# A change to a kernel

A Trainium2 kernel in raw Bass. Each change is traced through the code before it is run; then its result is given, and at the end why.

## The inputs

From the reference program:

~~~python
kernel_name = 'mk_adaln_ffn_d1_seqx_r4_e36ea9'
~~~

The reference program's inputs, by name, type and shape:

~~~text
x: float32 [2, 1024, 256]
cond_512: float32 [2, 128]
L0_cond_W_dec: float32 [128, 7710]
L0_cond_b_dec: float32 [7710]
L0_cond_V: float32 [30, 256]
L0_ffn_w1: float32 [1024, 256]
L0_ffn_w2: float32 [256, 1024]
~~~

## The kernel

This version passes the check below.

~~~python
import concourse.bass as bass
from concourse import mybir
from contextlib import ExitStack
FP32 = mybir.dt.float32
BF16 = mybir.dt.bfloat16
I16 = mybir.dt.int16
ALU = mybir.AluOpType
ACT = mybir.ActivationFunctionType
AXX = mybir.AxisListType.X
P = 128
OFFSET = 16384.0
MAGIC = 1.5 * 2 ** 23 + OFFSET
EPS = 1e-5
QMAX = 127.0
RANKS = 30
BANK_RANKS = 15
LOAD_RANKS = ((0, 8), (8, 15), (15, 23), (23, 30))
def adaln_ffn(nc, x, x_tr, small, w_dec, b_dec, w1_tr, w2_tr, out):
    B, S, D = x.shape
    TPB = S // P
    NT = B * TPB
    DC = D // P
    K = RANKS
    H = w1_tr.shape[2]
    HC = H // P
    HALF = H // 2
    NP = NT // 2
    NQD = NT // 4
    assert B == 2 and D == 2 * P and H == 8 * P and NT == 16
    BLOCKS = 4
    BN = BANK_RANKS * 32
    LOADS = DC * len(LOAD_RANKS)
    LAG = 4
    x_v = x.rearrange("b (p t) c -> p b t c", t=TPB)
    out_v = out.rearrange("b (p t) c -> p b t c", t=TPB)
    ctx = ExitStack()
    with ctx:
        def sb(name, shape, dt=FP32):
            return ctx.enter_context(nc.sbuf_tensor(name, shape, dt))
        def pb(name, shape, dt=FP32):
            return ctx.enter_context(nc.psum_tensor(name, shape, dt))
        def sem(name):
            return ctx.enter_context(nc.semaphore(name))
        x_sb = sb("x_sb", [P, B, TPB, D])
        x_t = sb("x_t", [P, NT, DC, P])
        w_dec_sb = [sb(f"w_dec_sb{n}", [P, BLOCKS, 32 * (k1 - k0)]) for n, (k0, k1) in enumerate(LOAD_RANKS * DC)]
        b_dec_sb = sb("b_dec_sb", [P, DC, 2, BN])
        small_sb = sb("small_sb", [P, small.shape[1]])
        u_sb = sb("u_sb", [P, DC, K, 32])
        u_last = sb("u_last", [P, B])
        warm = sb("warm", [P, 1])
        warm_h = sb("warm_h", [P, 512], BF16)
        ident = sb("ident", [P, P])
        ident_h = sb("ident_h", [P, P], BF16)
        ones = sb("ones", [P, P])
        w1_sb = sb("w1_sb", [P, DC, H])
        w2_sb = sb("w2_sb", [P, HC, D])
        w1_r = sb("w1_r", [P, DC, H])
        w2_r = sb("w2_r", [P, HC, D])
        w1_n = sb("w1_n", [P, DC, H], BF16)
        w2_n = sb("w2_n", [P, HC, D], BF16)
        w1_t = sb("w1_t", [P, DC, H], BF16)
        w2_t = sb("w2_t", [P, HC, D], BF16)
        w_abs = sb("w_abs", [P, H])
        w1_sum = sb("w1_sum", [P, 2])
        w2_sum = sb("w2_sum", [P, 2])
        s1 = sb("s1", [P, 2])
        s2 = sb("s2", [P, 2])
        z_t = [sb(f"z_t{k}", [P, P]) for k in range(2)]
        y_q = [sb(f"y_q{k}", [P, 2, D]) for k in range(2)]
        yq_h = [sb(f"yq_h{k}", [P, 2, D], BF16) for k in range(2)]
        yq_t = sb("yq_t", [P, NP, 2, DC, P], BF16)
        y_max = sb("y_max", [P, NP, 2])
        y_inv = sb("y_inv", [P, NP, 2])
        y_rcp = sb("y_rcp", [P, NP, 2])
        c1 = sb("c1", [P, NP, 2])
        NH, NQ, NB, NO = 4, 3, 3, 2
        h_sb = [sb(f"h_sb{k}", [P, H]) for k in range(NH)]
        h_q = [sb(f"h_q{k}", [P, H]) for k in range(NQ)]
        hq_h = [sb(f"hq_h{k}", [P, H], BF16) for k in range(NB)]
        hq_t = [sb(f"hq_t{k}", [P, HC, P], BF16) for k in range(LAG)]
        h_max = sb("h_max", [P, NT])
        h_inv = sb("h_inv", [P, NT])
        h_rcp = sb("h_rcp", [P, NT])
        c2 = sb("c2", [P, NT])
        last_max = sb("last_max", [P, 2])
        o_sb = [sb(f"o_sb{k}", [P, 2, D]) for k in range(NO)]
        mu = small_sb[:, 0:32]
        w_dec_last = small_sb[:, 32:32 + P]
        b_dec_last = small_sb[:, 32 + P:33 + P]
        v_sb = small_sb[:, 33 + P:33 + P + D]
        ps_h = [pb(f"ps_h{k}", [P, 2, 512]) for k in range(2)]
        ps_y = pb("ps_y", [P, 2, 512])
        ps_o = pb("ps_o", [P, 512])
        ps_z = pb("ps_z", [P, 512])
        def low_half(t):
            return t.bitcast(BF16).rearrange("p (n two) -> p n two", two=2)[:, :, 0]
        def bf16_blocks(bank, n):
            return bank[:, 0:n * P // 2].bitcast(BF16).rearrange("p (c q) -> p c q", c=n)
        yq_low = [low_half(y_q[k][:, :, :].rearrange("p t c -> p (t c)")) for k in range(2)]
        hq_low = [low_half(h_q[k][:, :]) for k in range(NQ)]
        ps_u = [ps_y, ps_h[1]]
        ps_ulast = ps_h[0][:, 0, 0:B]
        ps_idle = ps_h[0][:, 1, :]
        ps_sum = ps_z[:, D:D + 1]
        ps_yqt = [bf16_blocks(ps_o, DC), bf16_blocks(ps_z, DC), bf16_blocks(ps_o, 2 * DC)]
        y_of = [ps_h[1] if p == 1 else ps_y for p in range(NP)]
        ps_hqt = {NT - 2: [bf16_blocks(ps_z, HC // 2), bf16_blocks(ps_y[:, 1, :], HC // 2)],
                  NT - 1: [bf16_blocks(ps_h[0][:, half, :], HC // 2) for half in range(2)]}
        o_of = [ps_o[:, 0:D]] * (NT - 3) + [ps_y[:, 0, 0:D], ps_o[:, 0:D], ps_z[:, 0:D]]
        s_small = sem("small_loaded")
        s_wdec = [sem(f"w_dec_loaded{n}") for n in range(LOADS)]
        s_bdec = sem("b_dec_loaded")
        s_w1 = [sem(f"w1_loaded{a}") for a in range(DC)]
        s_w2 = [sem(f"w2_loaded{n}") for n in range(2)]
        s_xt = [sem(f"x_tr_loaded{n}") for n in range(4)]
        s_x = [sem(f"x_loaded{n}") for n in range(3)]
        s_warm = sem("warm_zeroed")
        s_warmh = sem("warm_h_zeroed")
        s_ident0 = sem("ident_zeroed")
        s_ident = sem("ident_ready")
        s_identh = sem("ident_bf16_ready")
        s_ones = sem("ones_ready")
        s_psz = sem("ps_z_zeroed")
        s_u = sem("u_product")
        s_usb = sem("u_ready")
        s_ulast = sem("u_bias_row_product")
        s_ulastc = sem("u_bias_row_ready")
        s_w1sum = sem("w1_magnitudes_summed")
        s_w2sum = sem("w2_magnitudes_summed")
        s_wtot = sem("weight_magnitudes_totalled")
        s_s1 = sem("w1_scale_ready")
        s_s2 = sem("w2_scale_ready")
        s_w1r = [sem(f"w1_rounded{a}") for a in range(DC)]
        s_w1n = [sem(f"w1_narrowed{a}") for a in range(DC)]
        s_w1q = [sem(f"w1_ready{a}") for a in range(DC)]
        s_w2r = [sem(f"w2_rounded{n}") for n in range(2)]
        s_w2n = [sem(f"w2_narrowed{n}") for n in range(2)]
        s_w2q = [sem(f"w2_ready{n}") for n in range(2)]
        z_done = sem("z_done")
        z_copied = sem("z_copied")
        y_done = sem("y_pair_done")
        y_max_ready = sem("y_max_ready")
        y_inv_ready = sem("y_inv_ready")
        y_rcp_ready = sem("y_rcp_ready")
        c1_ready = sem("c1_ready")
        yq_ready = sem("yq_ready")
        yqh_ready = sem("yq_bf16_ready")
        yqt_done = sem("first_quad_yq_transposed")
        yqt_copied = sem("first_quad_yqt_copied")
        yqt_landed = [sem(f"yqt_landed{k}") for k in range(2)]
        mm1_done = sem("mm1_done")
        gelu_done = sem("gelu_done")
        h_max_ready = sem("h_max_ready")
        h_inv_ready = sem("h_inv_ready")
        h_rcp_ready = sem("h_rcp_ready")
        c2_ready = sem("c2_ready")
        hq_ready = sem("hq_ready")
        hqh_first = sem("hq_bf16_first_half_ready")
        hqh_second = sem("hq_bf16_second_half_ready")
        hqt_landed = [sem(f"hqt_landed{k}") for k in range(LAG)]
        mm2_done = sem("mm2_done")
        out_ready = sem("out_ready")
        hqt14_done = sem("tile14_hqt_half_done")
        hqt14_copied = [sem(f"tile14_hqt_copied{n}") for n in range(2)]
        last_mm1 = sem("last_mm1_first_half_done")
        last_gelu = [sem(f"last_gelu_done{n}") for n in range(2)]
        last_max_ready = sem("last_h_half_maximum")
        last_hq = [sem(f"last_hq_ready{n}") for n in range(2)]
        last_hqt = sem("last_hqt_half_done")
        last_hqt_copied = [sem(f"last_hqt_copied{n}") for n in range(2)]
        store_done = [sem(f"store_done{k}") for k in range(NO)]
        def place(n):
            return n // TPB, n % TPB
        def pair_in(j, lead):
            n = j + lead
            return n // 2 if n % 2 == 0 and 3 <= n // 2 < NP else None
        Y, YQ = 5, 4
        def quad_in(j):
            n = j + Y + 1
            return n // 4 if n % 4 == 0 and 2 <= n // 4 < NQD else None
        def yqt_count(p):
            return 16 * (p // 2)
        block = ctx.enter_context(nc.Block())
        @block.sync
        def _(sp):
            starts = [0]
            for n in range(LOADS):
                k0, k1 = LOAD_RANKS[n % len(LOAD_RANKS)]
                starts.append(starts[-1] + BLOCKS * 32 * (k1 - k0))
            def load_wdec(n):
                sp.dma_start(w_dec_sb[n][:, :, :].rearrange("p q n -> p (q n)"), w_dec[:, starts[n]:starts[n + 1]]).then_inc(s_wdec[n], 16)
            def load_xt(n0, n1, done):
                sp.dma_start(x_t[:, n0:n1, :, :], x_tr[:, n0:n1, :, :]).then_inc(done, 16)
            def load_x(b, t0, t1, done):
                sp.dma_start(x_sb[:, b, t0:t1, :], x_v[:, b, t0:t1, :]).then_inc(done, 16)
            def transpose_yq(p):
                sp.wait_ge(yqh_ready, p - 1)
                sp.dma_start_transpose(yq_t[:, p, :, :, :].rearrange("p t c q -> p (t c) q"),
                                       yq_h[p % 2][:, :, :].rearrange("p t c -> p (t c)")).then_inc(yqt_landed[p % 2], 16)
            def transpose_hq(n):
                sp.wait_ge(hqh_first, n + 1)
                sp.wait_ge(hqh_second, n + 1)
                if n >= LAG:
                    sp.wait_ge(mm2_done, n - LAG + 1)
                sp.dma_start_transpose(hq_t[n % LAG][:, :, :], hq_h[n % NB][:, :]).then_inc(hqt_landed[n % LAG], 16)
            def store(n0, n1):
                b, t = place(n0)
                p, i = n0 // 2, n0 % 2
                sp.wait_ge(out_ready, n1)
                sp.dma_start(out_v[:, b, t:t + n1 - n0, :], o_sb[p % NO][:, i:i + n1 - n0, :]).then_inc(store_done[p % NO], 16)
            for a in range(DC):
                sp.dma_start(w1_sb[:, a, :], w1_tr[:, a, :]).then_inc(s_w1[a], 16)
            for n in range(LOADS - 1):
                load_wdec(n)
            load_xt(0, 2, s_xt[0])
            load_wdec(LOADS - 1)
            load_xt(2, 4, s_xt[1])
            for n in range(2):
                part = slice(n * HC // 2, (n + 1) * HC // 2)
                sp.dma_start(w2_sb[:, part, :], w2_tr[:, part, :]).then_inc(s_w2[n], 16)
            load_xt(4, 8, s_xt[2])
            load_xt(8, NT, s_xt[3])
            load_x(0, 0, TPB, s_x[0])
            for n in range(NT - 2):
                if n % 2 == 0 and (n + YQ) // 2 < NP:
                    transpose_yq((n + YQ) // 2)
                if n % 2 == 0 and n >= LAG:
                    store(n - LAG, n - LAG + 2)
                transpose_hq(n)
                if n == 1:
                    load_x(1, 0, TPB // 2, s_x[1])
                if n == 3:
                    load_x(1, TPB // 2, TPB, s_x[2])
            store(NT - 6, NT - 4)
            store(NT - 4, NT - 2)
            store(NT - 2, NT - 1)
            store(NT - 1, NT)
            for k in range(NO):
                sp.wait_ge(store_done[k], 16 * (NP // NO + (1 if k == (NP - 1) % NO else 0)))
        @block.gpsimd
        def _(pool):
            pool.memset(warm_h[:, :], 0.0).then_inc(s_warmh, 1)
            pool.memset(ones[:, :], 1.0).then_inc(s_ones, 1)
            pool.memset(warm[:, :], 0.0).then_inc(s_warm, 1)
            pool.memset(ident[:, :], 0.0).then_inc(s_ident0, 1)
            pool.wait_ge(s_ident0, 1)
            pool.affine_select(out=ident[:, :], in_=ident[:, :], compare_op=ALU.not_equal, fill=1.0, base=0,
                               pattern=[[-1, P]], channel_multiplier=1).then_inc(s_ident, 1)
            pool.wait_ge(s_ident, 1)
            pool.tensor_copy(ident_h[:, :], ident[:, :]).then_inc(s_identh, 1)
            def scale_y(p):
                pool.wait_ge(y_inv_ready, p + 1)
                if p == 0:
                    pool.wait_ge(s_s1, 1)
                pool.tensor_scalar(c1[:, p, :], y_inv[:, p, :], s1[:, 0:1], None, ALU.mult).then_inc(c1_ready, 1)
            def narrow_y(p):
                pool.wait_ge(yq_ready, 2 * p + 2)
                if p >= 4:
                    pool.wait_ge(yqt_landed[p % 2], yqt_count(p - 2))
                pool.tensor_scalar(yq_h[p % 2][:, :, :].rearrange("p t c -> p (t c)"),
                                   y_q[p % 2][:, :, :].rearrange("p t c -> p (t c)"), 1.0, -MAGIC,
                                   ALU.mult, ALU.add).then_inc(yqh_ready, 1)
            def round_w2(n):
                part = slice(n * HC // 2, (n + 1) * HC // 2)
                pool.wait_ge(s_s2, 2)
                pool.tensor_scalar(w2_r[:, part, :].rearrange("p t c -> p (t c)"), w2_sb[:, part, :].rearrange("p t c -> p (t c)"),
                                   s2[:, 1:2], MAGIC, ALU.mult, ALU.add).then_inc(s_w2r[n], 1)
            def scale_h(n):
                pool.wait_ge(h_inv_ready, n + 1)
                if n == 0:
                    pool.wait_ge(s_s2, 1)
                pool.tensor_tensor(c2[:, n:n + 1], h_inv[:, n:n + 1], s2[:, 0:1], ALU.mult).then_inc(c2_ready, 1)
            def quantise_h(n):
                pool.wait_ge(h_rcp_ready, n + 1)
                if n >= NQ:
                    pool.wait_ge(hqh_first, n - NQ + 1)
                    pool.wait_ge(hqh_second, n - NQ + 1)
                pool.tensor_scalar(h_q[n % NQ][:, :], h_sb[n % NH][:, :], h_rcp[:, n:n + 1], MAGIC,
                                   ALU.mult, ALU.add).then_inc(hq_ready, 1)
            def narrow_h(n):
                pool.wait_ge(hq_ready, n + 1)
                if n >= NB:
                    pool.wait_ge(hqt_landed[(n - NB) % LAG], 16 * ((n - NB) // LAG + 1))
                pool.tensor_scalar(hq_h[n % NB][:, HALF:], h_q[n % NQ][:, HALF:], 1.0, -MAGIC,
                                   ALU.mult, ALU.add).then_inc(hqh_second, 1)
            scale_y(0)
            scale_y(1)
            round_w2(0)
            scale_y(2)
            narrow_y(2)
            for j in range(NT - 1):
                p = pair_in(j, YQ)
                if p is not None:
                    scale_y(p)
                    narrow_y(p)
                quantise_h(j)
                if j < NT - 2:
                    narrow_h(j)
                scale_h(j)
            scale_h(NT - 1)
        @block.tensor
        def _(pe):
            def transpose_half(dst, src):
                return nc.tensor.transpose(dst, src, ident_h[:, :])
            def keep_warm(n):
                for _ in range(n):
                    nc.tensor.matmul(ps_idle, warm_h[:, 0:P], warm_h[:, :], start=True, stop=True)
            def product_b(a, h):
                if (a, h) == (0, 0):
                    pe.wait_ge(s_bdec, 16)
                    pe.wait_ge(s_ones, 1)
                for q in range(BLOCKS):
                    nc.tensor.matmul(ps_u[a][32 * q:32 * q + 32, h, 0:BN], ones[32 * q:32 * q + 1, 0:32],
                                     b_dec_sb[32 * q:32 * q + 1, a, h, :], start=True, stop=False)
            def product_u(n):
                a, h = n // 4, n % 4 // 2
                k0, k1 = (32 * (k - h * BANK_RANKS) for k in LOAD_RANKS[n % 4])
                pe.wait_ge(s_wdec[n], 16)
                for q in range(BLOCKS):
                    last = nc.tensor.matmul(ps_u[a][32 * q:32 * q + 32, h, k0:k1], mu, w_dec_sb[n][:, q, :],
                                            start=False, stop=(n % 2 == 1))
                last.then_inc(s_u, 1)
            def product_ulast():
                nc.tensor.matmul(ps_ulast, w_dec_last, mu[:, 0:B], start=True, stop=True).then_inc(s_ulast, 1)
            def total(part):
                for n in range(2):
                    last = nc.tensor.matmul(ps_sum, ones[:, :], part[:, n:n + 1], start=(n == 0), stop=(n == 1))
                last.then_inc(s_wtot, 1)
            def product_z(q, halves=range(DC)):
                for a in halves:
                    for i in range(4):
                        n = 4 * q + i
                        if q == 0 and a == 0 and i % 2 == 0:
                            pe.wait_ge(s_xt[i // 2], 16)
                        last = nc.tensor.matmul(ps_z[32 * i:32 * i + K, 0:P], u_sb[:, a, :, place(n)[0]], x_t[:, n, a, :],
                                                start=(a == 0), stop=(a == DC - 1))
                if DC - 1 in halves:
                    last.then_inc(z_done, 1)
            def product_y(p):
                pe.wait_ge(z_copied, p // 2 + 1)
                if p >= 2:
                    pe.wait_ge(yq_ready, 2 * p if p > 2 else 2)
                for i in range(2):
                    r = 32 * (2 * (p % 2) + i)
                    last = nc.tensor.matmul(y_of[p][:, i, 0:D], z_t[p // 2 % 2][r:r + K, :], v_sb[r:r + K, :], start=True, stop=True)
                last.then_inc(y_done, 1)
            def transpose_yq(n):
                pe.wait_ge(yq_ready, (1, 2, 4)[n])
                i0, i1 = ((0, 1), (1, 2), (0, 2))[n]
                for c in range(DC * i0, DC * i1):
                    last = transpose_half(ps_yqt[n][:, c - DC * i0, :], yq_low[n // 2][:, c * P:(c + 1) * P])
                last.then_inc(yqt_done, 1)
            def product_1(n):
                k, p = n % 2, n // 2
                if n < 3:
                    pe.wait_ge(yqt_copied, n + 1)
                elif n >= 4 and n % 2 == 0:
                    pe.wait_ge(yqt_landed[p % 2], yqt_count(p))
                if n == 1:
                    pe.wait_ge(yq_ready, 4)
                if n >= 2:
                    pe.wait_ge(gelu_done, n - 1)
                for half in range(2):
                    for c in range(DC):
                        last = nc.tensor.matmul(ps_h[k][:, half, :], yq_t[:, p, n % 2, c, :],
                                                w1_t[:, c, half * HALF:(half + 1) * HALF],
                                                start=(c == 0), stop=(c == DC - 1))
                    if n == NT - 1 and half == 0:
                        last.then_inc(last_mm1, 1)
                last.then_inc(mm1_done, 1)
            def product_2(n):
                k = n % LAG
                if n < NT - 2:
                    pe.wait_ge(hqt_landed[k], 16 * (n // LAG + 1))
                for half in range(2):
                    if n == 0:
                        pe.wait_ge(s_w2q[half], 1)
                    if n >= NT - 2:
                        pe.wait_ge((hqt14_copied, last_hqt_copied)[n - NT + 2][half], 1)
                if 1 <= n < NT - 3:
                    pe.wait_ge(out_ready, n)
                if n == NT - 2:
                    pe.wait_ge(out_ready, NT - 3)
                for t in range(HC):
                    last = nc.tensor.matmul(o_of[n], hq_t[k][:, t, :], w2_t[:, t, :], start=(t == 0), stop=(t == HC - 1))
                last.then_inc(mm2_done, 1)
            def transpose_14(half):
                if half == 0:
                    pe.wait_ge(hq_ready, NT - 1)
                for t in range(HC // 2):
                    c = half * HC // 2 + t
                    last = transpose_half(ps_hqt[NT - 2][half][:, t, :], hq_low[(NT - 2) % NQ][:, c * P:(c + 1) * P])
                last.then_inc(hqt14_done, 1)
            def transpose_last(half):
                pe.wait_ge(last_hq[half], 1)
                for t in range(HC // 2):
                    c = half * HC // 2 + t
                    last = transpose_half(ps_hqt[NT - 1][half][:, t, :], hq_low[(NT - 1) % NQ][:, c * P:(c + 1) * P])
                last.then_inc(last_hqt, 1)
            pe.wait_ge(s_warmh, 1)
            keep_warm(7)
            product_b(0, 0)
            pe.wait_ge(s_small, 16)
            product_ulast()
            product_b(0, 1)
            keep_warm(4)
            pe.wait_ge(s_psz, 1)
            pe.wait_ge(s_w1sum, 2)
            total(w1_sum)
            product_b(1, 0)
            product_u(0)
            keep_warm(2)
            product_u(1)
            product_b(1, 1)
            keep_warm(1)
            product_u(2)
            keep_warm(3)
            product_u(3)
            keep_warm(3)
            product_u(4)
            keep_warm(3)
            product_u(5)
            keep_warm(3)
            product_u(6)
            keep_warm(2)
            pe.wait_ge(s_s1, 1)
            product_u(7)
            pe.wait_ge(s_usb, 2)
            product_z(0, (0,))
            keep_warm(2)
            pe.wait_ge(s_usb, 4)
            product_z(0, (1,))
            keep_warm(1)
            product_y(0)
            product_y(1)
            keep_warm(4)
            pe.wait_ge(s_identh, 1)
            transpose_yq(0)
            transpose_yq(1)
            keep_warm(1)
            pe.wait_ge(s_ulastc, 1)
            for a in range(DC):
                pe.wait_ge(s_w1q[a], 1)
            product_1(0)
            pe.wait_ge(yqt_copied, 2)
            pe.wait_ge(s_xt[2], 16)
            product_z(1)
            transpose_yq(2)
            product_y(2)
            pe.wait_ge(s_w2sum, 2)
            total(w2_sum)
            product_1(1)
            product_y(3)
            for j in range(2, NT):
                product_1(j)
                q = quad_in(j)
                if q is not None:
                    if q == 2:
                        pe.wait_ge(s_xt[3], 16)
                        pe.wait_ge(s_s2, 1)
                    product_z(q)
                p = pair_in(j, Y)
                if p is not None:
                    product_y(p)
                if j >= LAG:
                    product_2(j - LAG)
            product_2(NT - 4)
            for half in range(2):
                transpose_14(half)
            for half in range(2):
                transpose_last(half)
            for n in range(NT - 3, NT):
                product_2(n)
        @block.scalar
        def _(act):
            def copy_q(dst, src):
                return nc.scalar.activation(dst, src.bitcast(I16), ACT.Copy, bias=-OFFSET)
            def magnitudes(w_half, part, done):
                nc.scalar.activation(w_abs[:, :], w_half, ACT.Abs, accum_out=part).then_inc(done, 1)
            def round_w(dst, src, scale, done):
                nc.scalar.activation(dst, src, ACT.Copy, bias=MAGIC, scale=scale).then_inc(done, 1)
            def quantise_y(p):
                act.wait_ge(y_rcp_ready, p + 1)
                if p >= 4:
                    act.wait_ge(yqh_ready, p - 3)
                elif p >= 2:
                    act.wait_ge(yqt_done, p)
                for i in range(2):
                    nc.scalar.activation(y_q[p % 2][:, i, :], y_of[p][:, i, 0:D], ACT.Copy,
                                         bias=MAGIC, scale=y_rcp[:, p, i:i + 1]).then_inc(yq_ready, 1)
            def gelu(n):
                k = n % NH
                act.wait_ge(mm1_done, n + 1)
                act.wait_ge(c1_ready, n // 2 + 1)
                if n >= NH:
                    act.wait_ge(hq_ready, n - NH + 1)
                nc.scalar.activation(h_sb[k][:, :], ps_h[n % 2][:, :, :].rearrange("p a n -> p (a n)"), ACT.Gelu,
                                     scale=c1[:, n // 2, n % 2:n % 2 + 1]).then_inc(gelu_done, 1)
            def narrow_h(n):
                act.wait_ge(hq_ready, n + 1)
                if n >= NB:
                    act.wait_ge(hqt_landed[(n - NB) % LAG], 16 * ((n - NB) // LAG + 1))
                nc.scalar.activation(hq_h[n % NB][:, 0:HALF], h_q[n % NQ][:, 0:HALF], ACT.Copy,
                                     bias=-MAGIC).then_inc(hqh_first, 1)
            act.dma_start(small_sb[:, :], small).then_inc(s_small, 16)
            act.dma_start(b_dec_sb[0:P:32, :, :, :].rearrange("q a h n -> q (a h n)"), b_dec).then_inc(s_bdec, 16)
            act.wait_ge(s_warm, 1)
            nc.scalar.activation(warm[:, :], warm[:, :], ACT.Gelu)
            act.wait_ge(s_w1[0], 16)
            magnitudes(w1_sb[:, 0, :], w1_sum[:, 0:1], s_w1sum)
            act.wait_ge(s_s1, 2)
            for a in range(DC):
                round_w(w1_r[:, a, :], w1_sb[:, a, :], s1[:, 1:2], s_w1r[a])
            quantise_y(0)
            act.wait_ge(s_w1sum, 2)
            act.wait_ge(s_w2[0], 16)
            magnitudes(w2_sb[:, 0:HC // 2, :].rearrange("p t c -> p (t c)"), w2_sum[:, 0:1], s_w2sum)
            quantise_y(1)
            gelu(0)
            quantise_y(2)
            gelu(1)
            act.wait_ge(s_s2, 2)
            round_w(w2_r[:, HC // 2:, :].rearrange("p t c -> p (t c)"), w2_sb[:, HC // 2:, :].rearrange("p t c -> p (t c)"),
                    s2[:, 1:2], s_w2r[1])
            for j in range(2, NT - 1):
                narrow_h(j - 2)
                gelu(j)
                if j == 2:
                    act.wait_ge(s_w2r[0], 1)
                    nc.scalar.activation(w2_n[:, 0:HC // 2, :].rearrange("p t c -> p (t c)"),
                                         w2_r[:, 0:HC // 2, :].rearrange("p t c -> p (t c)"), ACT.Copy,
                                         bias=-MAGIC).then_inc(s_w2n[0], 1)
                p = pair_in(j, YQ)
                if p is not None:
                    quantise_y(p)
            narrow_h(NT - 3)
            k = (NT - 1) % NH
            for half in range(2):
                act.wait_ge((last_mm1, mm1_done)[half], (1, NT)[half])
                act.wait_ge(hq_ready, NT - NH)
                nc.scalar.activation(h_sb[k][:, half * HALF:(half + 1) * HALF], ps_h[1][:, half, :], ACT.Gelu,
                                     scale=c1[:, NP - 1, 1:2]).then_inc(last_gelu[half], 1)
            act.wait_ge(hqt14_done, 1)
            act.wait_ge(mm2_done, NT - 2 - LAG + 1)
            copy_q(hq_t[(NT - 2) % LAG][:, 0:HC // 2, :], ps_hqt[NT - 2][0]).then_inc(hqt14_copied[0], 1)
            act.wait_ge(h_rcp_ready, NT)
            act.wait_ge(hqh_second, NT - NQ)
            nc.scalar.activation(h_q[(NT - 1) % NQ][:, HALF:], h_sb[k][:, HALF:H], ACT.Copy, bias=MAGIC,
                                 scale=h_rcp[:, NT - 1:NT]).then_inc(last_hq[1], 1)
            act.wait_ge(last_hqt, 2)
            act.wait_ge(mm2_done, NT - 1 - LAG + 1)
            copy_q(hq_t[(NT - 1) % LAG][:, HC // 2:, :], ps_hqt[NT - 1][1]).then_inc(last_hqt_copied[1], 1)
        @block.vector
        def _(dve):
            def copy_q(dst, src):
                return nc.vector.tensor_scalar(dst, src.bitcast(I16), -OFFSET, None, ALU.add)
            def magnitudes(w_half, part, done):
                nc.vector.tensor_reduce(part, w_half, AXX, ALU.add, apply_absolute_value=True).then_inc(done, 1)
            def scales(s, n, ready):
                dve.wait_ge(s_wtot, n)
                nc.vector.tensor_scalar(s[:, 0:1], ps_sum, 1.0 / (H * D), EPS, ALU.mult, ALU.max).then_inc(ready, 1)
                dve.wait_ge(ready, 1)
                nc.vector.reciprocal(s[:, 1:2], s[:, 0:1]).then_inc(ready, 1)
            def narrow_w(dst, src, ready, done):
                dve.wait_ge(ready, 1)
                nc.vector.tensor_scalar(dst, src, -MAGIC, None, ALU.add).then_inc(done, 1)
            def clip_w(dst, src, ready, done):
                dve.wait_ge(ready, 1)
                nc.vector.tensor_scalar(dst, src, 1.0, -1.0, ALU.min, ALU.max).then_inc(done, 1)
            def turn_u(a, h):
                dve.wait_ge(s_u, 4 * a + 2 * h + 2)
                nc.vector.transpose(u_sb[:, a, h * BANK_RANKS:(h + 1) * BANK_RANKS, :].rearrange("p k r -> p (k r)"),
                                    ps_u[a][:, h, 0:BN]).then_inc(s_usb, 1)
            def add_u_last(q):
                dve.wait_ge(z_done, q + 1)
                if q == 0:
                    dve.wait_ge(s_ulastc, 1)
                if q >= 2:
                    dve.wait_ge(y_done, 2 * q - 2)
                b = place(4 * q)[0]
                nc.vector.tensor_scalar(z_t[q % 2][:, :], ps_z[:, 0:P], u_last[:, b:b + 1], None, ALU.add).then_inc(z_copied, 1)
            def y_maximum(p):
                dve.wait_ge(y_done, p + 1)
                nc.vector.tensor_reduce(y_max[:, p, :], y_of[p][:, :, 0:D], AXX, ALU.max,
                                        apply_absolute_value=True).then_inc(y_max_ready, 1)
            def y_scales(p):
                dve.wait_ge(y_max_ready, p + 1)
                nc.vector.tensor_scalar(y_inv[:, p, :], y_max[:, p, :], EPS, 1.0 / QMAX,
                                        ALU.max, ALU.mult).then_inc(y_inv_ready, 1)
                dve.wait_ge(y_inv_ready, p + 1)
                nc.vector.reciprocal(y_rcp[:, p, :], y_inv[:, p, :]).then_inc(y_rcp_ready, 1)
            def copy_yqt(n):
                dve.wait_ge(yqt_done, n + 1)
                p, i0, i1 = ((0, 0, 1), (0, 1, 2), (1, 0, 2))[n]
                copy_q(yq_t[:, p, i0:i1, :, :].rearrange("p t c q -> p (t c) q"), ps_yqt[n]).then_inc(yqt_copied, 1)
            def h_maximum(n):
                dve.wait_ge(gelu_done, n + 1)
                nc.vector.tensor_reduce(h_max[:, n:n + 1], h_sb[n % NH][:, :], AXX, ALU.max,
                                        apply_absolute_value=True).then_inc(h_max_ready, 1)
            def h_scales(n):
                dve.wait_ge(h_max_ready, n + 1)
                nc.vector.tensor_scalar(h_inv[:, n:n + 1], h_max[:, n:n + 1], EPS, 1.0 / QMAX,
                                        ALU.max, ALU.mult).then_inc(h_inv_ready, 1)
                dve.wait_ge(h_inv_ready, n + 1)
                nc.vector.reciprocal(h_rcp[:, n:n + 1], h_inv[:, n:n + 1]).then_inc(h_rcp_ready, 1)
            def output(n):
                b, t = place(n)
                dve.wait_ge(mm2_done, n + 1)
                dve.wait_ge(c2_ready, n + 1)
                if n == 0:
                    dve.wait_ge(s_x[0], 16)
                if n >= TPB and n % (TPB // 2) == 0:
                    dve.wait_ge(s_x[1 + (n - TPB) // (TPB // 2)], 16)
                p, i = n // 2, n % 2
                if p >= NO and i == 0:
                    dve.wait_ge(store_done[p % NO], 16 * (p // NO))
                nc.vector.scalar_tensor_tensor(o_sb[p % NO][:, i, :], o_of[n], c2[:, n:n + 1], x_sb[:, b, t, :],
                                               ALU.mult, ALU.add).then_inc(out_ready, 1)
            nc.vector.memset(ps_z[:, :], 0.0).then_inc(s_psz, 1)
            dve.wait_ge(s_w1[1], 16)
            magnitudes(w1_sb[:, 1, :], w1_sum[:, 1:2], s_w1sum)
            scales(s1, 1, s_s1)
            dve.wait_ge(s_small, 16)
            dve.wait_ge(s_ulast, 1)
            nc.vector.tensor_scalar(u_last[:, :], ps_ulast, b_dec_last, None, ALU.add).then_inc(s_ulastc, 1)
            for a in range(DC):
                narrow_w(w1_n[:, a, :], w1_r[:, a, :], s_w1r[a], s_w1n[a])
                clip_w(w1_t[:, a, :], w1_n[:, a, :], s_w1n[a], s_w1q[a])
                turn_u(0, a)
            turn_u(1, 0)
            turn_u(1, 1)
            add_u_last(0)
            y_maximum(0)
            y_scales(0)
            y_maximum(1)
            copy_yqt(0)
            y_scales(1)
            copy_yqt(1)
            dve.wait_ge(s_w2[1], 16)
            magnitudes(w2_sb[:, HC // 2:, :].rearrange("p t c -> p (t c)"), w2_sum[:, 1:2], s_w2sum)
            add_u_last(1)
            copy_yqt(2)
            scales(s2, 2, s_s2)
            y_maximum(2)
            y_scales(2)
            for j in range(NT - 1):
                q = quad_in(j)
                if q is not None:
                    add_u_last(q)
                p = pair_in(j, YQ)
                if p is not None:
                    y_maximum(p)
                    y_scales(p)
                if j >= LAG:
                    output(j - LAG)
                h_maximum(j)
                h_scales(j)
                if j == 1:
                    second = slice(HC // 2, HC)
                    narrow_w(w2_n[:, second, :], w2_r[:, second, :], s_w2r[1], s_w2n[1])
                    clip_w(w2_t[:, second, :], w2_n[:, second, :], s_w2n[1], s_w2q[1])
                if j == 2:
                    clip_w(w2_t[:, 0:HC // 2, :], w2_n[:, 0:HC // 2, :], s_w2n[0], s_w2q[0])
            k = (NT - 1) % NH
            output(NT - 1 - LAG)
            for half in range(2):
                dve.wait_ge(last_gelu[half], 1)
                nc.vector.tensor_reduce(last_max[:, half:half + 1], h_sb[k][:, half * HALF:(half + 1) * HALF], AXX,
                                        ALU.max, apply_absolute_value=True).then_inc(last_max_ready, 1)
            dve.wait_ge(last_max_ready, 2)
            nc.vector.tensor_tensor(h_max[:, NT - 1:NT], last_max[:, 0:1], last_max[:, 1:2], ALU.max).then_inc(h_max_ready, 1)
            h_scales(NT - 1)
            dve.wait_ge(h_rcp_ready, NT)
            dve.wait_ge(hqh_first, NT - NQ)
            nc.vector.tensor_scalar(h_q[(NT - 1) % NQ][:, 0:HALF], h_sb[k][:, 0:HALF], h_rcp[:, NT - 1:NT], MAGIC,
                                    ALU.mult, ALU.add).then_inc(last_hq[0], 1)
            dve.wait_ge(hqt14_done, 2)
            dve.wait_ge(mm2_done, NT - 2 - LAG + 1)
            copy_q(hq_t[(NT - 2) % LAG][:, HC // 2:, :], ps_hqt[NT - 2][1]).then_inc(hqt14_copied[1], 1)
            output(NT - LAG)
            dve.wait_ge(last_hqt, 1)
            dve.wait_ge(mm2_done, NT - 1 - LAG + 1)
            copy_q(hq_t[(NT - 1) % LAG][:, 0:HC // 2, :], ps_hqt[NT - 1][0]).then_inc(last_hqt_copied[0], 1)
            output(NT - 3)
            output(NT - 2)
            output(NT - 1)
_OUT = (2, 1024, 256)
def _laid_out(x, cond_512, L0_cond_W_dec, L0_cond_b_dec, L0_cond_V, L0_ffn_w1, L0_ffn_w2):
    import numpy as _np
    B, S, D = x.shape
    K, H = L0_cond_V.shape[0], L0_ffn_w1.shape[0]
    DC, HC, TPB = D // P, H // P, S // P
    assert K == RANKS
    def quadrants(rows):
        a = _np.zeros((4, 32) + rows.shape[1:], rows.dtype)
        a[:, :K] = rows
        return a.reshape((P,) + rows.shape[1:])
    x_tr = x.reshape(B, P, TPB, DC, P).transpose(4, 0, 2, 3, 1).reshape(P, B * TPB, DC, P)
    small = _np.concatenate([_np.tile(cond_512.T, (1, 32 // B)), quadrants(L0_cond_W_dec[:, D * K:].T).T,
                             quadrants(L0_cond_b_dec[D * K:, None]), quadrants(L0_cond_V)], axis=1)
    w = L0_cond_W_dec[:, :D * K].reshape(P, DC, 4, 32, K).transpose(0, 1, 2, 4, 3)
    w_dec = _np.concatenate([w[:, a, :, k0:k1, :].reshape(P, -1) for a in range(DC) for k0, k1 in LOAD_RANKS], axis=1)
    b_dec = L0_cond_b_dec[:D * K].reshape(DC, 4, 32, K).transpose(1, 0, 3, 2).reshape(4, -1)
    w1_tr = L0_ffn_w1.T.reshape(DC, P, H).transpose(1, 0, 2)
    w2_tr = L0_ffn_w2.T.reshape(HC, P, D).transpose(1, 0, 2)
    return {"x": x, "x_tr": x_tr, "small": small, "w_dec": w_dec, "b_dec": b_dec, "w1_tr": w1_tr, "w2_tr": w2_tr}
def kernel(**inputs):
    import numpy as _np
    import concourse.bacc as _bacc
    from concourse import mybir as _mybir
    from concourse.bass_utils import run_bass_kernel_spmd as _run
    nc = _bacc.Bacc("TRN2", target_bir_lowering=False, num_devices=1)
    arrays, args = {}, []
    for name, a in _laid_out(**{name: _np.asarray(a) for name, a in inputs.items()}).items():
        a = _np.ascontiguousarray(a)
        arrays[f"in_{name}_dram"] = a
        args.append(nc.dram_tensor(f"in_{name}_dram", a.shape, _mybir.dt.from_np(a.dtype), kind="ExternalInput").ap())
    args.append(nc.dram_tensor("out_dram", _OUT, FP32, kind="ExternalOutput").ap())
    adaln_ffn(nc, *args)
    r = _run(nc, [arrays], core_ids=[0])
    return r.results[0]["out_dram"]
~~~

## The check

Each version is built for the chip and then run in the instruction-level simulator with its race detector on. The run must end, and the outputs must be finite and agree with the reference within bounds. A version can fail by a data race, a semaphore race, a deadlock, NaN or inf, wrong values, a read of memory that it has not written, or a refusal by the build. The simulator fills memory that was never written with NaN and refuses most reads of bytes that still belong to an earlier tile.

## Change 1, to the kernel above

~~~diff
--- before.py
+++ after.py
@@ -15,7 +15,7 @@
 RANKS = 30
 BANK_RANKS = 15
 LOAD_RANKS = ((0, 8), (8, 15), (15, 23), (23, 30))
-def adaln_ffn(nc, x, x_tr, small, w_dec, b_dec, w1_tr, w2_tr, out):
+def adaln_ffn(nc, x, x_tr, small, w_dec, w1_tr, w2_tr, out):
     B, S, D = x.shape
     TPB = S // P
     NT = B * TPB
@@ -44,9 +44,9 @@
         x_sb = sb("x_sb", [P, B, TPB, D])
         x_t = sb("x_t", [P, NT, DC, P])
         w_dec_sb = [sb(f"w_dec_sb{n}", [P, BLOCKS, 32 * (k1 - k0)]) for n, (k0, k1) in enumerate(LOAD_RANKS * DC)]
-        b_dec_sb = sb("b_dec_sb", [P, DC, 2, BN])
         small_sb = sb("small_sb", [P, small.shape[1]])
-        u_sb = sb("u_sb", [P, DC, K, 32])
+        u_copies = sb("u_copies", [P, DC, K, 32])
+        u_sb = sb("u_sb", [P, DC, K, B])
         u_last = sb("u_last", [P, B])
         warm = sb("warm", [P, 1])
         warm_h = sb("warm_h", [P, 512], BF16)
@@ -70,7 +70,6 @@
         y_q = [sb(f"y_q{k}", [P, 2, D]) for k in range(2)]
         yq_h = [sb(f"yq_h{k}", [P, 2, D], BF16) for k in range(2)]
         yq_t = sb("yq_t", [P, NP, 2, DC, P], BF16)
-        y_max = sb("y_max", [P, NP, 2])
         y_inv = sb("y_inv", [P, NP, 2])
         y_rcp = sb("y_rcp", [P, NP, 2])
         c1 = sb("c1", [P, NP, 2])
@@ -89,6 +88,7 @@
         w_dec_last = small_sb[:, 32:32 + P]
         b_dec_last = small_sb[:, 32 + P:33 + P]
         v_sb = small_sb[:, 33 + P:33 + P + D]
+        b_dec_sb = small_sb[:, 33 + P + D:].rearrange("p (a k) -> p a k", a=DC)
         ps_h = [pb(f"ps_h{k}", [P, 2, 512]) for k in range(2)]
         ps_y = pb("ps_y", [P, 2, 512])
         ps_o = pb("ps_o", [P, 512])
@@ -105,12 +105,12 @@
         ps_sum = ps_z[:, D:D + 1]
         ps_yqt = [bf16_blocks(ps_o, DC), bf16_blocks(ps_z, DC), bf16_blocks(ps_o, 2 * DC)]
         y_of = [ps_h[1] if p == 1 else ps_y for p in range(NP)]
+        y_max = [y_of[p][:, 0, D:D + 2] for p in range(NP)]
         ps_hqt = {NT - 2: [bf16_blocks(ps_z, HC // 2), bf16_blocks(ps_y[:, 1, :], HC // 2)],
                   NT - 1: [bf16_blocks(ps_h[0][:, half, :], HC // 2) for half in range(2)]}
         o_of = [ps_o[:, 0:D]] * (NT - 3) + [ps_y[:, 0, 0:D], ps_o[:, 0:D], ps_z[:, 0:D]]
         s_small = sem("small_loaded")
         s_wdec = [sem(f"w_dec_loaded{n}") for n in range(LOADS)]
-        s_bdec = sem("b_dec_loaded")
         s_w1 = [sem(f"w1_loaded{a}") for a in range(DC)]
         s_w2 = [sem(f"w2_loaded{n}") for n in range(2)]
         s_xt = [sem(f"x_tr_loaded{n}") for n in range(4)]
@@ -123,6 +123,7 @@
         s_ones = sem("ones_ready")
         s_psz = sem("ps_z_zeroed")
         s_u = sem("u_product")
+        s_uturn = sem("u_turned")
         s_usb = sem("u_ready")
         s_ulast = sem("u_bias_row_product")
         s_ulastc = sem("u_bias_row_ready")
@@ -250,7 +251,7 @@
             pool.wait_ge(s_ident, 1)
             pool.tensor_copy(ident_h[:, :], ident[:, :]).then_inc(s_identh, 1)
             def scale_y(p):
-                pool.wait_ge(y_inv_ready, p + 1)
+                pool.wait_ge(y_inv_ready, 2 * p + 2)
                 if p == 0:
                     pool.wait_ge(s_s1, 1)
                 pool.tensor_scalar(c1[:, p, :], y_inv[:, p, :], s1[:, 0:1], None, ALU.mult).then_inc(c1_ready, 1)
@@ -306,20 +307,13 @@
             def keep_warm(n):
                 for _ in range(n):
                     nc.tensor.matmul(ps_idle, warm_h[:, 0:P], warm_h[:, :], start=True, stop=True)
-            def product_b(a, h):
-                if (a, h) == (0, 0):
-                    pe.wait_ge(s_bdec, 16)
-                    pe.wait_ge(s_ones, 1)
-                for q in range(BLOCKS):
-                    nc.tensor.matmul(ps_u[a][32 * q:32 * q + 32, h, 0:BN], ones[32 * q:32 * q + 1, 0:32],
-                                     b_dec_sb[32 * q:32 * q + 1, a, h, :], start=True, stop=False)
             def product_u(n):
                 a, h = n // 4, n % 4 // 2
                 k0, k1 = (32 * (k - h * BANK_RANKS) for k in LOAD_RANKS[n % 4])
                 pe.wait_ge(s_wdec[n], 16)
                 for q in range(BLOCKS):
                     last = nc.tensor.matmul(ps_u[a][32 * q:32 * q + 32, h, k0:k1], mu, w_dec_sb[n][:, q, :],
-                                            start=False, stop=(n % 2 == 1))
+                                            start=True, stop=True)
                 last.then_inc(s_u, 1)
             def product_ulast():
                 nc.tensor.matmul(ps_ulast, w_dec_last, mu[:, 0:B], start=True, stop=True).then_inc(s_ulast, 1)
@@ -399,33 +393,23 @@
                     last = transpose_half(ps_hqt[NT - 1][half][:, t, :], hq_low[(NT - 1) % NQ][:, c * P:(c + 1) * P])
                 last.then_inc(last_hqt, 1)
             pe.wait_ge(s_warmh, 1)
-            keep_warm(7)
-            product_b(0, 0)
+            keep_warm(9)
             pe.wait_ge(s_small, 16)
             product_ulast()
-            product_b(0, 1)
-            keep_warm(4)
+            keep_warm(7)
+            product_u(0)
+            keep_warm(2)
+            product_u(1)
+            pe.wait_ge(s_ones, 1)
             pe.wait_ge(s_psz, 1)
             pe.wait_ge(s_w1sum, 2)
             total(w1_sum)
-            product_b(1, 0)
-            product_u(0)
-            keep_warm(2)
-            product_u(1)
-            product_b(1, 1)
-            keep_warm(1)
-            product_u(2)
+            for n in range(2, LOADS - 1):
+                keep_warm(2)
+                product_u(n)
             keep_warm(3)
-            product_u(3)
-            keep_warm(3)
-            product_u(4)
-            keep_warm(3)
-            product_u(5)
-            keep_warm(3)
-            product_u(6)
-            keep_warm(2)
             pe.wait_ge(s_s1, 1)
-            product_u(7)
+            product_u(LOADS - 1)
             pe.wait_ge(s_usb, 2)
             product_z(0, (0,))
             keep_warm(2)
@@ -446,11 +430,11 @@
             pe.wait_ge(yqt_copied, 2)
             pe.wait_ge(s_xt[2], 16)
             product_z(1)
+            product_1(1)
             transpose_yq(2)
-            product_y(2)
             pe.wait_ge(s_w2sum, 2)
             total(w2_sum)
-            product_1(1)
+            product_y(2)
             product_y(3)
             for j in range(2, NT):
                 product_1(j)
@@ -460,11 +444,11 @@
                         pe.wait_ge(s_xt[3], 16)
                         pe.wait_ge(s_s2, 1)
                     product_z(q)
+                if j >= LAG:
+                    product_2(j - LAG)
                 p = pair_in(j, Y)
                 if p is not None:
                     product_y(p)
-                if j >= LAG:
-                    product_2(j - LAG)
             product_2(NT - 4)
             for half in range(2):
                 transpose_14(half)
@@ -481,12 +465,12 @@
             def round_w(dst, src, scale, done):
                 nc.scalar.activation(dst, src, ACT.Copy, bias=MAGIC, scale=scale).then_inc(done, 1)
             def quantise_y(p):
-                act.wait_ge(y_rcp_ready, p + 1)
                 if p >= 4:
                     act.wait_ge(yqh_ready, p - 3)
                 elif p >= 2:
                     act.wait_ge(yqt_done, p)
                 for i in range(2):
+                    act.wait_ge(y_rcp_ready, 2 * p + 1 + (i if p == 0 else 1))
                     nc.scalar.activation(y_q[p % 2][:, i, :], y_of[p][:, i, 0:D], ACT.Copy,
                                          bias=MAGIC, scale=y_rcp[:, p, i:i + 1]).then_inc(yq_ready, 1)
             def gelu(n):
@@ -504,7 +488,6 @@
                 nc.scalar.activation(hq_h[n % NB][:, 0:HALF], h_q[n % NQ][:, 0:HALF], ACT.Copy,
                                      bias=-MAGIC).then_inc(hqh_first, 1)
             act.dma_start(small_sb[:, :], small).then_inc(s_small, 16)
-            act.dma_start(b_dec_sb[0:P:32, :, :, :].rearrange("q a h n -> q (a h n)"), b_dec).then_inc(s_bdec, 16)
             act.wait_ge(s_warm, 1)
             nc.scalar.activation(warm[:, :], warm[:, :], ACT.Gelu)
             act.wait_ge(s_w1[0], 16)
@@ -518,8 +501,8 @@
             magnitudes(w2_sb[:, 0:HC // 2, :].rearrange("p t c -> p (t c)"), w2_sum[:, 0:1], s_w2sum)
             quantise_y(1)
             gelu(0)
+            gelu(1)
             quantise_y(2)
-            gelu(1)
             act.wait_ge(s_s2, 2)
             round_w(w2_r[:, HC // 2:, :].rearrange("p t c -> p (t c)"), w2_sb[:, HC // 2:, :].rearrange("p t c -> p (t c)"),
                     s2[:, 1:2], s_w2r[1])
@@ -569,9 +552,12 @@
                 dve.wait_ge(ready, 1)
                 nc.vector.tensor_scalar(dst, src, 1.0, -1.0, ALU.min, ALU.max).then_inc(done, 1)
             def turn_u(a, h):
+                ranks = slice(h * BANK_RANKS, (h + 1) * BANK_RANKS)
                 dve.wait_ge(s_u, 4 * a + 2 * h + 2)
-                nc.vector.transpose(u_sb[:, a, h * BANK_RANKS:(h + 1) * BANK_RANKS, :].rearrange("p k r -> p (k r)"),
-                                    ps_u[a][:, h, 0:BN]).then_inc(s_usb, 1)
+                nc.vector.transpose(u_copies[:, a, ranks, :].rearrange("p k r -> p (k r)"), ps_u[a][:, h, 0:BN]).then_inc(s_uturn, 1)
+                dve.wait_ge(s_uturn, 2 * a + h + 1)
+                nc.vector.tensor_tensor(u_sb[:, a, ranks, :], u_copies[:, a, ranks, 0:B],
+                                        b_dec_sb[:, a, ranks].unsqueeze(2).broadcast_to([P, BANK_RANKS, B]), ALU.add).then_inc(s_usb, 1)
             def add_u_last(q):
                 dve.wait_ge(z_done, q + 1)
                 if q == 0:
@@ -580,16 +566,16 @@
                     dve.wait_ge(y_done, 2 * q - 2)
                 b = place(4 * q)[0]
                 nc.vector.tensor_scalar(z_t[q % 2][:, :], ps_z[:, 0:P], u_last[:, b:b + 1], None, ALU.add).then_inc(z_copied, 1)
-            def y_maximum(p):
+            def y_maximum(p, i0=0, i1=2):
                 dve.wait_ge(y_done, p + 1)
-                nc.vector.tensor_reduce(y_max[:, p, :], y_of[p][:, :, 0:D], AXX, ALU.max,
-                                        apply_absolute_value=True).then_inc(y_max_ready, 1)
-            def y_scales(p):
-                dve.wait_ge(y_max_ready, p + 1)
-                nc.vector.tensor_scalar(y_inv[:, p, :], y_max[:, p, :], EPS, 1.0 / QMAX,
-                                        ALU.max, ALU.mult).then_inc(y_inv_ready, 1)
-                dve.wait_ge(y_inv_ready, p + 1)
-                nc.vector.reciprocal(y_rcp[:, p, :], y_inv[:, p, :]).then_inc(y_rcp_ready, 1)
+                nc.vector.tensor_reduce(y_max[p][:, i0:i1], y_of[p][:, i0:i1, 0:D], AXX, ALU.max,
+                                        apply_absolute_value=True).then_inc(y_max_ready, i1 - i0)
+            def y_scales(p, i0=0, i1=2):
+                dve.wait_ge(y_max_ready, 2 * p + i1)
+                nc.vector.tensor_scalar(y_inv[:, p, i0:i1], y_max[p][:, i0:i1], EPS, 1.0 / QMAX,
+                                        ALU.max, ALU.mult).then_inc(y_inv_ready, i1 - i0)
+                dve.wait_ge(y_inv_ready, 2 * p + i1)
+                nc.vector.reciprocal(y_rcp[:, p, i0:i1], y_inv[:, p, i0:i1]).then_inc(y_rcp_ready, i1 - i0)
             def copy_yqt(n):
                 dve.wait_ge(yqt_done, n + 1)
                 p, i0, i1 = ((0, 0, 1), (0, 1, 2), (1, 0, 2))[n]
@@ -624,15 +610,17 @@
             dve.wait_ge(s_small, 16)
             dve.wait_ge(s_ulast, 1)
             nc.vector.tensor_scalar(u_last[:, :], ps_ulast, b_dec_last, None, ALU.add).then_inc(s_ulastc, 1)
+            turn_u(0, 0)
             for a in range(DC):
                 narrow_w(w1_n[:, a, :], w1_r[:, a, :], s_w1r[a], s_w1n[a])
                 clip_w(w1_t[:, a, :], w1_n[:, a, :], s_w1n[a], s_w1q[a])
-                turn_u(0, a)
+            turn_u(0, 1)
             turn_u(1, 0)
             turn_u(1, 1)
             add_u_last(0)
-            y_maximum(0)
-            y_scales(0)
+            for i in range(2):
+                y_maximum(0, i, i + 1)
+                y_scales(0, i, i + 1)
             y_maximum(1)
             copy_yqt(0)
             y_scales(1)
@@ -641,9 +629,6 @@
             magnitudes(w2_sb[:, HC // 2:, :].rearrange("p t c -> p (t c)"), w2_sum[:, 1:2], s_w2sum)
             add_u_last(1)
             copy_yqt(2)
-            scales(s2, 2, s_s2)
-            y_maximum(2)
-            y_scales(2)
             for j in range(NT - 1):
                 q = quad_in(j)
                 if q is not None:
@@ -656,6 +641,10 @@
                     output(j - LAG)
                 h_maximum(j)
                 h_scales(j)
+                if j == 0:
+                    scales(s2, 2, s_s2)
+                    y_maximum(2)
+                    y_scales(2)
                 if j == 1:
                     second = slice(HC // 2, HC)
                     narrow_w(w2_n[:, second, :], w2_r[:, second, :], s_w2r[1], s_w2n[1])
@@ -698,13 +687,13 @@
         return a.reshape((P,) + rows.shape[1:])
     x_tr = x.reshape(B, P, TPB, DC, P).transpose(4, 0, 2, 3, 1).reshape(P, B * TPB, DC, P)
     small = _np.concatenate([_np.tile(cond_512.T, (1, 32 // B)), quadrants(L0_cond_W_dec[:, D * K:].T).T,
-                             quadrants(L0_cond_b_dec[D * K:, None]), quadrants(L0_cond_V)], axis=1)
+                             quadrants(L0_cond_b_dec[D * K:, None]), quadrants(L0_cond_V),
+                             L0_cond_b_dec[:D * K].reshape(DC, P, K).transpose(1, 0, 2).reshape(P, -1)], axis=1)
     w = L0_cond_W_dec[:, :D * K].reshape(P, DC, 4, 32, K).transpose(0, 1, 2, 4, 3)
     w_dec = _np.concatenate([w[:, a, :, k0:k1, :].reshape(P, -1) for a in range(DC) for k0, k1 in LOAD_RANKS], axis=1)
-    b_dec = L0_cond_b_dec[:D * K].reshape(DC, 4, 32, K).transpose(1, 0, 3, 2).reshape(4, -1)
     w1_tr = L0_ffn_w1.T.reshape(DC, P, H).transpose(1, 0, 2)
     w2_tr = L0_ffn_w2.T.reshape(HC, P, D).transpose(1, 0, 2)
-    return {"x": x, "x_tr": x_tr, "small": small, "w_dec": w_dec, "b_dec": b_dec, "w1_tr": w1_tr, "w2_tr": w2_tr}
+    return {"x": x, "x_tr": x_tr, "small": small, "w_dec": w_dec, "w1_tr": w1_tr, "w2_tr": w2_tr}
 def kernel(**inputs):
     import numpy as _np
     import concourse.bacc as _bacc
~~~

### Trace

1. Hunks in order:
- `b_dec` leaves the arguments; its full-size buffer, load and `s_bdec` go. The biases become the tail of `small`.
- `u_copies` takes the transpose; `u_sb` shrinks to `[P, DC, K, B]`. `s_uturn` is added.
- `y_max` moves from SBUF to `y_of[p][:, 0, D:D + 2]`, in PSUM.
- `scale_y` waits for `2 * p + 2`.
- `product_b` goes; `product_u` uses `start=True, stop=True`. Warm-ups and `total(w1_sum)` move, with `s_ones` waited for separately.
- On PE, `product_1(1)` moves before `transpose_yq(2)`, `total(w2_sum)` before `product_y(2)`, and `product_2` before `product_y` in the loop.
- On ACT, `quantise_y` waits per half for pair 0, and `gelu(1)` precedes `quantise_y(2)`.
- On DVE, `turn_u` gains an add, `y_maximum`/`y_scales` gain halves, `turn_u(0, 0)` moves earlier, and the `s2` scales and pair 2 move into j == 0.
- The host packs the bias and drops `b_dec`.

2. Bias layout. `small` has 32+128+1+256+60 = 477 columns; the tail from 33+P+D = 417 holds 60 = DC*K columns. Host order is `reshape(DC, P, K).transpose(1, 0, 2)`, so partition c holds (a, k), matching `"p (a k) -> p a k"`. DVE waits `s_small` for 16 before any `turn_u`. The broadcast adds one bias to both batches. The bytes and values agree.

3. `product_u`. Load 0 writes columns 0:256 of a bank, load 1 columns 256:480, on four 32-partition blocks. Does the second `start=True` damage the first? The Trainium skill's PSUM page says that it clears bits, not data, and neither range accumulates further. The 480 columns are all written before `turn_u`, which waits for `s_u` of 2, 4, 6, 8. The transpose fills `u_copies`; `s_uturn` of 1, 2, 3, 4 guards the add; `s_usb` reaches 2 and 4 for `product_z`. The DVE order (0,0), (0,1), (1,0), (1,1) matches these counts. This place holds.

4. `total(w1_sum)` now has `s_ones`, `s_psz` and `s_w1sum` in front. `product_u(7)` follows `s_s1` of 1, so `product_z(0)` into ps_z comes after DVE has read `ps_sum`. Nothing is lost with the removed wait.

5. Counts. `y_max_ready` rises 1, 2 for pair 0, then by two: 4, 6 and so on. `y_scales(p)` waits for `2p + i1`. `y_inv_ready` and `y_rcp_ready` follow likewise. `quantise_y(0)` waits for 1, then 2; pair 1 waits for 4, pair 7 for 16. `scale_y(7)` waits for 16. One engine increments each, in order, so the thresholds fit.

6. Does the reordering deadlock?
- PE `product_1(1)` needs `yqt_copied` 2 and `yq_ready` 4, both produced before DVE's `add_u_last(1)`.
- DVE `copy_yqt(2)` needs `yqt_done` 3, which PE reaches after `product_1(1)`.
- DVE j == 0 needs `gelu_done` 1, then `s_wtot` 2, then `y_done` 3; ACT supplies the first and PE the other two without needing later DVE work, since `product_y(2)` waits only for `z_copied` 2 and `yq_ready` 2.
- ACT `gelu(1)` needs `mm1_done` 2; `quantise_y(2)` then lets `product_y(3)` see `yq_ready` 6.
- Middle trip, PE j=5: `product_2(1)` needs `out_ready` 1, from DVE j=4, then `product_y(5)` serves DVE j=6.
- At PE j=9, `product_2(5)` needs `output(4)` from DVE j=8, then `product_y(7)` serves DVE j=10. The tail is unchanged.

No cycle appears.

7. `y_max` in PSUM: legal for DVE, fp32, one PSUM input each. Its columns 256:258 lie outside `y_of[:, :, 0:D]`. For pair 1 they lie in ps_h[1], overwritten by `product_1(1)`, which waits for `yq_ready` 4, and that follows `y_rcp_ready` 4. For pairs 3 to 7, `product_y(p)` waits for `yq_ready` of 2p, after the previous scales. Bytes are safe.

8. Pair 0 by bank. ps_y is `[P, 2, 512]` fp32, so index 0 is one 2 KiB bank and index 1 the next. After the first `y_scales(0, 0, 1)`, `y_rcp_ready` is 1, and ACT passes `act.wait_ge(y_rcp_ready, ... 1)` and reads `y_of[p][:, i, 0:D]` with i=0: bank 0, all partitions. DVE goes on to `y_maximum(0, 1, 2)`. It reads bank 1 but writes `y_max[p][:, i0:i1]`, column 257 of bank 0. Then `y_scales(0, 1, 2)` reads that column. Is there a wait between that ACT read and this DVE write? DVE waits only for `y_done` of 1, already met, and then its own semaphores; `yq_ready` is waited for by no DVE instruction. The bytes differ, but the Trainium skill's PSUM page names a ScalarE read against a VectorE access in one bank and quadrant as a collision even at disjoint columns. Nothing separates these two.

9. ps_z around `total(w2_sum)`. The DVE increments `s_w2sum` in `magnitudes` before `add_u_last(1)`, which reads `ps_z[:, 0:P]` and then increments `z_copied` to 2. Formerly `product_y(2)`, with `pe.wait_ge(z_copied, 2)`, stood before `total(w2_sum)`. Now PE needs `yq_ready` 4 and `s_w2sum` 2 before `total` writes `ps_z[:, D:D + 1]`. ACT's half of `s_w2sum` comes before `quantise_y(1)`; neither it nor `transpose_yq(2)` implies `z_copied` 2. So the PE write to column 256 and the DVE read of columns 0:128 share a bank with no order. This is a second bank conflict. By contrast, `pe.wait_ge(s_s2, 1)` before `product_z(2)` still protects the reverse direction.

10. The other moved bank uses close. `transpose_yq(2)` writes ps_o, already drained by `copy_yqt(0)` through `yqt_copied` 2. `product_2(0)` writes ps_o after `product_1(2)` waited for `yqt_copied` 3. `product_1(1)` overwrites ps_h[1] only after pair 1 has been quantised.

11. Weighing. Arithmetic, counts and progress hold. Two same-bank pairs lack any ordering: ACT's read of ps_y bank 0 against DVE's new `y_max` write, released by the same point of progress and likely to overlap, and the `total(w2_sum)` write against `add_u_last(1)`. The former is met first. Values would probably be right if only bytes counted; a detector that includes bank conflicts should report a data race.

Verdict before the run: it fails with a data race (chance of passing: 13 in 100).

### Result

The version failed with a data race.

~~~text
PsumBankConflict: PSUM bank conflict (core 0): Activation READ(ps_y) and the earlier DVE WRITE(ps_y) both use PSUM bank 4, partitions 0-31, and nothing orders them: the earlier instruction is DVE instruction #22 and engine Activation is only synchronized with DVE instructions through #21.
Prior Instruction I-985 : DVE TensorReduce wait:S[y_pair_done]>=1 out=[dt.float32@ps_y_set+257:[[1024, 128], [1, 1]]] in=[dt.float32@ps_y_set+512:[[1024, 128], [512, 1], [1, 256]]] op=AluOpType.max axis=AxisListType.X apply_absolute_value=True  update:S[y_max_ready]++1
Current Instruction I-785 : ACT Activation wait:S[y_rcp_ready]>=1 out=[dt.float32@y_q0_set:[[512, 128], [1, 256]]] in=[dt.float32@ps_y_set:[[1024, 128], [1, 256]], 12599296, dt.float32@y_rcp_set:[[16, 128], [1, 1]], 0] func=ActivationFunctionType.Copy  update:S[yq_ready]++1
~~~

## Trying a fix

Step 8 found this fault: in `ps_y`, the DVE TensorReduce writes column 257 in bank 4 while the Activation, released by `y_rcp_ready` of 1, reads that bank. Each maximum belongs in its own half's bank. Step 9's `ps_z` pair also needs a wait for `z_copied` of 2 before `total(w2_sum)`.

~~~diff
--- before.py
+++ after.py
@@ -106,5 +106,5 @@
         ps_yqt = [bf16_blocks(ps_o, DC), bf16_blocks(ps_z, DC), bf16_blocks(ps_o, 2 * DC)]
         y_of = [ps_h[1] if p == 1 else ps_y for p in range(NP)]
-        y_max = [y_of[p][:, 0, D:D + 2] for p in range(NP)]
+        y_max = [y_of[p][:, :, D] for p in range(NP)]
         ps_hqt = {NT - 2: [bf16_blocks(ps_z, HC // 2), bf16_blocks(ps_y[:, 1, :], HC // 2)],
                   NT - 1: [bf16_blocks(ps_h[0][:, half, :], HC // 2) for half in range(2)]}
@@ -434,4 +434,5 @@
             transpose_yq(2)
             pe.wait_ge(s_w2sum, 2)
+            pe.wait_ge(z_copied, 2)
             total(w2_sum)
             product_y(2)
~~~

Pair 0's second maximum now stays in bank 1 of `ps_y`, so the first half's Activation has bank 0 to itself; other pairs are quantised only after both scales. The new PE wait is met by `add_u_last(1)`, which needs only `z_done` of 2, already sent, so no cycle forms. Remaining risks are the 512-element step of the two-column output, which spans two banks, and an ordering fault elsewhere that this message hid. Both look small. Chance of passing: 87 in 100.

The patched version passed the check.

The pass confirms that the two hunks together leave nothing for the check to report; the patched version was not run on a chip. Both cure by the code, but no run tested either alone, and no message named the `ps_z` pair. Given up is the overlap of `total(w2_sum)` with `add_u_last(1)`; the next product, `product_y(2)`, waits for `z_copied` of 2 anyway. Pair 0's split and the maxima in PSUM stay.

## Why change 1 failed

The rule is the Trainium skill's PSUM page: a ScalarE and a VectorE access to one bank and quadrant collide, even at different columns. Before the change the maxima lay in SBUF, and `y_rcp_ready` first rose after both halves of pair 0 had been reduced and scaled, so no DVE access to that pair was left.

A chip is exposed too (not run): if the accesses overlap, the page gives error 1004 and mostly wrong data for the reader.

The trace in hindsight. The verdict before the run was right, and step 8 decided it. Step 9's second fault is real by the code, though no run reported it: neither `yq_ready` 4 nor `s_w2sum` 2 implies that `add_u_last(1)` has read ps_z. The patched version orders that pair as well. Step 6 is false in "both produced before DVE's `add_u_last(1)`": ACT raises `yq_ready` to 4 and DVE never waits for it, so only the `yqt_copied` input is certain to come earlier. The deadlock finding stands.

To carry over. When a small result moves into spare PSUM columns and a pair is split so that another engine may start on its first half, check which bank the second half's result is written to, not only which bank it reads.
